# A change to a kernel

A Trainium2 kernel in raw Bass. Each change is traced through the code before it is run; then its result is given, and at the end why.

## The inputs

The reference program's inputs, by name, type and shape:

~~~text
x: float32 [2, 256, 128]
ctx_1024: float32 [2, 512, 128]
mask_BxSxS2_bk1: bool [2, 256, 512]
L0_attn_ln1_g: float32 [128]
L0_attn_ln1_b: float32 [128]
L0_attn_ln_g: float32 [128]
L0_attn_ln_b: float32 [128]
L0_attn_w1_w: float32 [128, 128]
L0_attn_w1_b: float32 [128]
L0_attn_v1_w: float32 [128, 128]
L0_attn_v1_b: float32 [128]
L0_attn_w2_w: float32 [128, 128]
L0_attn_w2_b: float32 [128]
L0_attn_conv_w: float32 [128, 1, 3]
L0_attn_dt_w: float32 [128, 128]
L0_attn_dt_b: float32 [128]
L0_attn_Bp_w: float32 [128, 16]
L0_attn_Bp_b: float32 [16]
L0_attn_Cp_w: float32 [128, 16]
L0_attn_Cp_b: float32 [16]
L0_attn_A_log: float32 [128, 16]
L0_attn_D_p: float32 [128]
L0_attn_ln2_g: float32 [128]
L0_attn_ln2_b: float32 [128]
L0_attn_ff1_w: float32 [128, 384]
L0_attn_ff1_b: float32 [384]
L0_attn_ff2_w: float32 [384, 128]
L0_attn_ff2_b: float32 [128]
L0_xattn_cos: float32 [512, 32]
L0_xattn_sin: float32 [512, 32]
L0_xattn_ln_lat_g: float32 [128]
L0_xattn_ln_lat_b: float32 [128]
L0_xattn_ln_ctx_g: float32 [128]
L0_xattn_ln_ctx_b: float32 [128]
L0_xattn_Wq: float32 [128, 1024]
L0_xattn_Wkv: float32 [128, 2048]
L0_xattn_Wo: float32 [1024, 128]
L0_xattn_bo: float32 [128]
L0_ffn_router_w: float32 [8, 128]
L0_ffn_expert_w1: float32 [8, 512, 128]
L0_ffn_expert_w2: float32 [8, 128, 512]
L1_attn_Wd_q_w: float32 [128, 64]
L1_attn_Wd_q_b: float32 [64]
L1_attn_Wu_q_w: float32 [64, 128]
L1_attn_Wu_q_b: float32 [128]
L1_attn_Wq_r_w: float32 [64, 128]
L1_attn_Wq_r_b: float32 [128]
L1_attn_Wk_r_w: float32 [128, 128]
L1_attn_Wk_r_b: float32 [128]
L1_attn_Wd_kv_w: float32 [128, 64]
L1_attn_Wd_kv_b: float32 [64]
L1_attn_Wu_k_w: float32 [64, 128]
L1_attn_Wu_k_b: float32 [128]
L1_attn_Wu_v_w: float32 [64, 128]
L1_attn_Wu_v_b: float32 [128]
L1_attn_Wo_w: float32 [128, 128]
L1_attn_Wo_b: float32 [128]
L1_xattn_Wq: float32 [128, 16, 8]
L1_xattn_bq: float32 [16, 8]
L1_xattn_Wk: float32 [128, 16, 8]
L1_xattn_bk: float32 [16, 8]
L1_xattn_Wv: float32 [128, 16, 8]
L1_xattn_bv: float32 [16, 8]
L1_xattn_Wo: float32 [16, 8, 128]
L1_xattn_bo: float32 [128]
L1_ffn_gate_w: float32 [32, 128]
L1_ffn_e_bias: float32 [32]
L1_ffn_up_w: float32 [32, 64, 128]
L1_ffn_down_w: float32 [32, 128, 64]
L1_ffn_shared_up_w: float32 [256, 128]
L1_ffn_shared_down_w: float32 [128, 256]
~~~

## The kernel

This version passes the check below. Parts that the changes do not touch are left out, as marked.

~~~python
from contextlib import ExitStack
import numpy as np
from concourse import mybir
P = 128
D = 128
B, T = 2, 256
N = B * T
NJ = N // P
CS = 512
NC_TILES = B * CS // P
STATE = 16
GD = P // STATE
NG = D // GD
H = 16
DH0 = 64
DH = 8
NPAIR = H // 2
HB = H // 2
NB = 2 * B
FF = 3
E0, F0 = 8, 512 // P
E1, I1 = 32, 64
C1 = E1 * I1 // P
SH = 256 // P
PARTS = 3
STACK = PARTS * PARTS * DH
EPS = 1e-5
CLIP = 11.0
BIG = 2.0 ** 100
FAR = 3.0e38
VEC = {}
# ... lines 32 to 38 left out
NVEC = sum(w for _, w in VEC.values())
ROWV = ("ln1_g", "ln1_b", "w2_b", "ff2_b", "bo0", "Wu_v_b", "Wo_b", "bv", "bo1")
NORMS = ("ln1", "ln", "ctx", "ln2", "post0", "lat", "post1", "post2", "post3", "post4", "post5")
def program(nc, a, out):
    f32, bf16, u8 = mybir.dt.float32, mybir.dt.bfloat16, mybir.dt.uint8
    ALU, ACT, AX = mybir.AluOpType, mybir.ActivationFunctionType, mybir.AxisListType
    ctx = ExitStack()
    with ctx:
        def sb(name, shape, dt=f32):
            return ctx.enter_context(nc.sbuf_tensor(name, shape, dt))
        def sem(name):
            return ctx.enter_context(nc.semaphore(name))
        def region(name, words):
            t = sb(name, [P, words])
            def take(at, shape, dt=f32):
                n = int(np.prod(shape[1:])) // {f32: 1, bf16: 2, u8: 4}[dt]
                piece = t[0:shape[0], at:at + n]
                names = "abcde"[:len(shape) - 1]
                piece = piece if dt == f32 else piece.bitcast(dt)
                if len(shape) == 2:
                    return piece
                return piece.rearrange(f"p ({' '.join(names)}) -> p {' '.join(names)}",
                                       **dict(zip(names[1:], shape[2:])))
            return take
# ... lines 63 to 69 left out
        w_a1 = sb("w_a1", [P, 2 * 64 + 3 * P])
        w_u1 = sb("w_u1", [P, 3, P])
        rope1 = sb("rope1", [P, 2, T])
        w_x1 = sb("w_x1", [P, 4, D])
# ... lines 74 to 77 left out
        sel = region("sel", 1024)
        sel_g = sel(0, [P, NG, P], bf16)
        sel_e = sel(0, [PARTS * E1, C1, P], bf16)
        attn_w = region("attn_w", 5 * 8 * P)
# ... lines 82 to 87 left out
        qs = late(0, [STACK + PARTS, H, N], bf16)
# ... lines 89 to 94 left out
        cmf = late(4096, [E1, 2, N])
        def v(name, i=0, rows=P):
            at = VEC[name][0] + i
            return vec[0:rows, at:at + 1]
        def rv4(name):
            return rowv[:, ROWV.index(name):ROWV.index(name) + 1, :].broadcast_to([P, NJ, D])
# ... lines 101 to 128 left out
        ctx_r = region("ctx_r", 3 * 1024)
        rope0 = ctx_r(0, [P, 2, CS])
        cxnT = ctx_r(1024, [P, B * CS])
        cx = ctx_r(2048, [P, NC_TILES, D])
        parts1 = {"qa": ctx_r(0, [P, PARTS, N], bf16), "ka": ctx_r(768, [P, PARTS, N], bf16),
                  "qx": ctx_r(0, [P, PARTS, N], bf16), "kx": ctx_r(1536, [P, PARTS, B * CS], bf16)}
        cxT = ctx_r(2048, [P, B * CS])
        kT0 = big1(0, [P, 2, B * CS])
        kt1 = big1(2048, [P, 2, CS])
        kt2 = big1(3072, [P, 2, CS])
        qT0 = big1(4096, [P, 2, N])
        ex = big1(5120, [P, 3, 1024])
# ... lines 141 to 153 left out
        ks = {"a": big2(0, [P, H, N], bf16), "x": big1(0, [P, H, B * CS], bf16)}
# ... lines 155 to 175 left out
        cmb = sb("cmb", [P, NJ, E1])
        hh = big2(0, [P, C1, N])
        hsh = big1(0, [P, SH, N])
        ps = ctx.enter_context(nc.psum_tensor("ps", [P, 8, 512], f32))
        LAST = {"a": "k", "x": "q"}
        scr = {k: nc.dram_tensor(f"parts_{k}", [PARTS, 1 if k[0] == LAST[k[1]] else PARTS, P, w],
                                 bf16, kind="Internal").ap()
               for k, w in (("qa", N), ("ka", N), ("qx", N), ("kx", B * CS))}
        ld = {k: sem(f"loaded_{k}") for k in (
            "x", "vec", "rowv", "ident", "mix", "sel", "cx", "cxT", "ff", "rope0", "x0", "e0", "a1",
            "x1", "mask", "e1", "ones_a", "ones_x")}
        norm_var = sem("norm_var")
        norm_rstd = sem("norm_rstd")
        norm_out = sem("norm_out")
        consts = sem("consts")
        dve_own, act_own, pool_own = sem("dve_own"), sem("act_own"), sem("pool_own")
        S = {k: sem(k) for k in (
# ... lines 193 to 203 left out
            "g1_ps", "g1_exp", "cmb_done", "cmbT_ps", "cms_done", "up1_ps", "relu_done", "cb_ps",
            "h1_done", "sq_even", "sq_odd", "y1_ps", "rope_signed", "ones")}
        for L in "ax":
            for k in ("q_parts", "k_parts", "q_scr", "k_scr", "stack0", "stack1", "smax_ps",
                      "redmax", "mT_ps", "nm_done", "nm_stack0", "nm_stack1", "s_ps", "e_exp", "e_used", "o_sb",
                      "oT_ps", "o_norm", "aT_ps", "aT_done", "y_ps"):
                S[f"{L}_{k}"] = sem(f"{L}_{k}")
        def normed_tiles(name, j=None):
            tiles = [NC_TILES if n == "ctx" else NJ for n in NORMS[:NORMS.index(name) + 1]]
            return sum(tiles) if j is None else sum(tiles[:-1]) + j + 1
        def own(eng, chain):
            count = [0]
            def link(ins):
                count[0] += 1
                ins.then_inc(chain, 1)
                eng.wait_ge(chain, count[0])
            return link
        ORDER = [4 * (s % 4) + s // 4 for s in range(NG)]
        KEYS = {"a": T, "x": CS}
        MT_BANK = (4, 7, 7, 7)
        AHEAD = {"a": 12, "x": 16}
        def row_steps(L):
            return 2 * HB * KEYS[L] // 512
        def row_bank(L, m):
            return 6 + m % 2 if m >= row_steps(L) + AHEAD[L] else m % 4
        def rows_beside(L, n):
            m = row_steps(L) + AHEAD[L] + 2 * n
            return [(i,) + divmod(i, row_steps(L)) for i in (m, m + 1) if i < NB * row_steps(L)]
        def last_rows(L, n):
            for _, k, i in rows_beside(L, n):
                if i == row_steps(L) - 1:
                    return [k]
            return []
        UP1 = (2, 3, 0, 1)
        def hidden(m):
            return hsh[:, m, :] if m < SH else hh[:, m - SH, :]
        block = ctx.enter_context(nc.Block())
        def stack(eng, L, which, b):
            dst, w = (qs, T) if which == "q" else (ks[L], KEYS[L])
            rows = scr[which + L].rearrange("x y (d h) t -> (x y d) h t", h=H)
            last = which == LAST[L]
            eng.wait_ge(S[f"{L}_{which}_scr"], 16 if last else 16 * PARTS)
            copies = PARTS if last else 1
            for i in range(copies):
                n = STACK // copies
                eng.dma_start(dst[i * n:(i + 1) * n, :, b * w:(b + 1) * w],
                              rows[:, :, b * w:(b + 1) * w]).then_inc(S[f"{L}_stack{b}"], 16)
        @block.sync
        def _(sp):
            sp.dma_start(x[:], a["x"]).then_inc(ld["x"], 16)
# ... lines 254 to 256 left out
            sp.dma_start(w_mix[:], a["w_mix"]).then_inc(ld["mix"], 16)
            sp.dma_start(sel_g[:], a["sel_g"]).then_inc(ld["sel"], 16)
            sp.dma_start(sel_y[:], a["sel_y"]).then_inc(ld["sel"], 16)
            sp.dma_start(cx[:], a["cx"]).then_inc(ld["cx"], 16)
            sp.dma_start(w_ff[:], a["w_ff"]).then_inc(ld["ff"], 16)
            sp.dma_start(w_x1[:], a["w_x1"]).then_inc(ld["x1"], 16)
            sp.dma_start(rope0[:], a["rope0"]).then_inc(ld["rope0"], 16)
            sp.dma_start(w_x0[:], a["w_x0"]).then_inc(ld["x0"], 16)
            sp.dma_start(neg_i[:], a["neg_i"]).then_inc(ld["mask"], 16)
            sp.dma_start(w_r0[:], a["w_r0"]).then_inc(ld["e0"], 16)
            sp.dma_start(w_up0[:], a["w_up0"]).then_inc(ld["e0"], 16)
            sp.dma_start(w_dn0[:], a["w_dn0"]).then_inc(ld["e0"], 16)
            sp.dma_start(w_a1[:], a["w_a1"]).then_inc(ld["a1"], 16)
            sp.dma_start(w_u1[:], a["w_u1"]).then_inc(ld["a1"], 16)
            sp.dma_start(rope1[:], a["rope1"]).then_inc(ld["a1"], 16)
            sp.dma_start(w_g1[:], a["w_g1"]).then_inc(ld["e1"], 16)
            sp.dma_start(w_sh[:], a["w_sh"]).then_inc(ld["e1"], 16)
            sp.dma_start(eb[:], a["eb"].partition_broadcast(P)).then_inc(ld["e1"], 16)
            def park(L, which):
                s = f"{L}_{which}"
                sp.wait_ge(S[f"{s}_parts"], 1)
                for i in range(1 if which == LAST[L] else PARTS):
                    sp.dma_start(scr[which + L][:, i].rearrange("p r t -> r p t"),
                                 parts1[which + L]).then_inc(S[f"{s}_scr"], 16)
            def spread_max(L):
                for k in range(NB):
                    b, h0 = k // 2, HB * (k % 2)
                    sp.wait_ge(S[f"{L}_nm_done"], k + 1)
                    for i in range(PARTS):
                        sp.dma_start(qs[STACK + i:STACK + i + 1, h0:h0 + HB, b * T:(b + 1) * T],
                                     nmp[:, k % 2, i, :]).then_inc(S[f"{L}_nm_stack{k % 2}"], 16)
            sp.wait_ge(S["cxnT_ps"], 2)
            sp.dma_start(cxT, a["cxT"]).then_inc(ld["cxT"], 16)
            sp.wait_ge(S["y0_ps"], 1)
            sp.dma_start(mq8, a["mq8"]).then_inc(ld["mask"], 16)
            sp.dma_start(mk8, a["mk8"]).then_inc(ld["mask"], 16)
            sp.dma_start(ks["a"][STACK:STACK + PARTS, :, :], a["ones"][:, :, 0:N]
                         ).then_inc(ld["ones_a"], 16)
            sp.dma_start(w_up1, a["w_up1"]).then_inc(ld["e1"], 16)
            sp.dma_start(w_dn1, a["w_dn1"]).then_inc(ld["e1"], 16)
            park("x", "k")
            sp.wait_ge(S["dn0_ps"], E0)
            sp.dma_start(ks["x"][STACK:STACK + PARTS, :, :], a["ones"]).then_inc(ld["ones_x"], 16)
            for b in range(B):
                stack(sp, "x", "k", b)
            park("a", "q")
            stack(sp, "a", "q", 0)
            park("a", "k")
            stack(sp, "a", "k", 0)
            spread_max("a")
            sp.wait_ge(S["a_s_ps"], B * (H // 4) * (T // P))
            park("x", "q")
            stack(sp, "x", "q", 0)
            spread_max("x")
            sp.wait_ge(S["x_s_ps"], B * (H // 4) * (CS // P))
            sp.dma_start(sel_e, a["sel_e"]).then_inc(ld["e1"], 16)
            sp.wait_ge(norm_out, normed_tiles(NORMS[-1]))
            sp.dma_start(out, normed[:]).then_inc(S["stored"], 16)
# ... lines 315 to 326 left out
            def root(name):
                k = NORMS.index(name)
                nt = NC_TILES if name == "ctx" else NJ
                pool.wait_ge(norm_var, k + 1)
                link(nc.gpsimd.tensor_scalar(vareps[:, 0:nt], meanvar[:, k, 0:nt, 1], EPS, None,
                                             ALU.add))
                nc.gpsimd.tensor_tensor(rstd[:, k, 0:nt], vareps[:, 0:nt], neghalf[:, 0:nt],
                                        ALU.pow).then_inc(norm_rstd, 1)
                pool.wait_ge(norm_rstd, k + 1)
# ... lines 336 to 353 left out
            def rotated0(c, b):
                n = B * c + b
                pool.wait_ge(S["k0_mul"], 2 * n + 2)
                if c >= 2:
                    pool.wait_ge(S["s0_ps"], 4 * (c - 1))
                nc.gpsimd.tensor_tensor(kT0[:, c % 2, b * CS:(b + 1) * CS], kt1[:, n % 2, :],
                                        kt2[:, n % 2, :], ALU.add).then_inc(S["k0_done"], 1)
# ... lines 361 to 402 left out
        def _(act):
            link = own(act, act_own)
            def to_cols(dst, bank, ready, done, scale=None, bias=None, n=1):
                act.wait_ge(S[ready], n)
                if scale is None:
                    nc.scalar.activation(dst, ps[:, bank, :], ACT.Copy).then_inc(S[done], 1)
                else:
                    nc.scalar.activation(dst, ps[:, bank, :], ACT.Identity, scale=scale,
                                         bias=bias).then_inc(S[done], 1)
# ... lines 412 to 442 left out
            for i in range(2):
                to_cols(cxnT[:, i * 512:(i + 1) * 512], 6 + i, "cxnT_ps", "cxnT_done",
                        v("ctx_g"), v("ctx_b"), i + 1)
            def evac0(c, kind):
                if kind == "q":
                    act.wait_ge(S["q0_ps"], c + 1)
# ... lines 449 to 488 left out
            for i in range(2):
                act.wait_ge(S["kx_ps"], i + 1)
                nc.scalar.activation(kxf[:, i * 512:(i + 1) * 512], ps[:, 4 + i, :], ACT.Identity,
                                     bias=v("bk")).then_inc(S["kx_done"], 1)
            to_cols(xT[:], 0, "xT_ps", "xT_done", n=4)
            act.wait_ge(S["r0_max"], 1)
# ... lines 495 to 505 left out
            nc.scalar.activation(latent, ps[:, 1, :], ACT.Identity, bias=v("Wd_b")
                                 ).then_inc(S["cdown_done"], 1)
            def attend(L):
                nk = KEYS[L] // P
                scale = 1.0 / float(np.sqrt(np.float32(H + 64 + 64))) if L == "a" else 1.0
                for n in range(B * (H // 4) * nk):
                    act.wait_ge(S[f"{L}_s_ps"], n + 1)
                    if n >= 3:
                        act.wait_ge(S[f"{L}_e_used"], n - 2)
                    nc.scalar.activation(ex1[:, n % 3, :].rearrange("p (r n) -> p r n", r=2),
                                         ps[:, 2 * (n % 2):2 * (n % 2) + 2, :], ACT.Exp, scale=scale
                                         ).then_inc(S[f"{L}_e_exp"], 1)
                act.wait_ge(S[f"{L}_aT_ps"], 1)
                nc.scalar.activation(aoT1[:], ps[:, 6, :], ACT.Copy).then_inc(S[f"{L}_aT_done"], 1)
            stack(act, "a", "q", 1)
            stack(act, "a", "k", 1)
            attend("a")
            to_cols(xT[:], 0, "xT_ps", "xT_done", n=6)
            stack(act, "x", "q", 1)
            attend("x")
            to_cols(xT[:], 0, "xT_ps", "xT_done", n=7)
            act.wait_ge(S["g1_ps"], 1)
            nc.scalar.activation(lg1[:, 0], ps[:, 1, 0:NJ * E1].rearrange("p (j e) -> p j e", j=NJ),
                                 ACT.Exp, scale=-1.0).then_inc(S["g1_exp"], 1)
            for m in range(SH + C1):
                act.wait_ge(S["up1_ps"], m + 1)
                if m >= 4 and m % 2:
# ... lines 533 to 540 left out
        def _(dve):
            link = own(dve, dve_own)
            def layernorm(name, src, dst, meanwhile=None):
                k = NORMS.index(name)
                nt = src.shape[1]
# ... lines 546 to 560 left out
            def split(src, parts, rest, done):
                link(nc.vector.tensor_copy(parts[0], src))
                link(nc.vector.tensor_tensor(rest, src, parts[0], ALU.subtract))
                link(nc.vector.tensor_copy(parts[1], rest))
                nc.vector.tensor_tensor(parts[2], rest, parts[1], ALU.subtract).then_inc(done, 1)
# ... lines 566 to 626 left out
            def rotary(c, b):
                n = B * c + b
                for i, dst in enumerate((kt1, kt2)):
                    dve.wait_ge(S["k0_ps"], 2 * n + i + 1)
                    if n >= 2:
                        dve.wait_ge(S["k0_done"], n - 1)
                    nc.vector.tensor_tensor(dst[:, n % 2, :], ps[:, 6 + i, :], rope0[:, i, :],
                                            ALU.mult).then_inc(S["k0_mul"], 1)
            for b in range(B):
                rotary(0, b)
            def add_and_norm(bank, ready, n, res, name, meanwhile=None):
                dve.wait_ge(S[ready], n)
                dve.wait_ge(S["res_ready"], res)
                link(nc.vector.tensor_tensor(flat(summed), ps[:, bank, :], flat(resid), ALU.add))
                layernorm(name, summed[:], x, meanwhile)
            add_and_norm(4, "ff2_ps", 1, 2, "post0", lambda: rotary(1, 0))
            def normed0(c, b):
                dve.wait_ge(S["o0_ps"], 2 * c + b + 1)
                dst = aoT[:, c, b * T:(b + 1) * T]
                link(nc.vector.reciprocal(dst, ps[:, 4 + b, T:2 * T]))
                nc.vector.tensor_tensor(dst, ps[:, 4 + b, 0:T], dst, ALU.mult
                                        ).then_inc(S["o0_norm"], 1)
# ... lines 649 to 687 left out
            for e in range(E0):
# ... lines 689 to 696 left out
                if e == 0:
                    dve.wait_ge(ld["mask"], 48)
                    nc.vector.tensor_scalar(mq[:], mq8[:], -BIG, None, ALU.mult
                                            ).then_inc(S["mask_done"], 1)
# ... lines 701 to 707 left out
            def values_of(L):
                return v1[L][:, :, 0:H * 2 * DH].rearrange("p j (h w) -> p j h w", h=H)[:, :, :, 0:DH]
            def rotated(i, banks, biases, dst, done):
                dve.wait_ge(S["qa_ps"], i + 1)
                cos = rope1[:, 0:1, :].broadcast_to([P, B, T])
# ... lines 713 to 718 left out
                link(nc.vector.scalar_tensor_tensor(dtmp[:, 2, :], ps[:, banks[0], :], v(biases[0]),
                                                    dtmp[:, 0, :], ALU.add, ALU.add))
                nc.vector.tensor_tensor(dst, dtmp[:, 2, :], dtmp[:, 1, :], ALU.add).then_inc(done, 1)
                dve.wait_ge(done, i + 1)
            dve.wait_ge(S["ones"], 1)
# ... lines 724 to 740 left out
            def row_max(L, m, k, i):
# ... lines 742 to 747 left out
                if L == "x":
                    nc.vector.tensor_tensor_reduce(ps[:, bank, :], ps[:, bank, :],
                                                   mq[:, 2 * b + q, :], 1.0, -FAR, ALU.add, ALU.max,
                                                   dst).then_inc(S[f"{L}_redmax"], 1)
                else:
                    nc.vector.tensor_reduce(
                        dst, ps[:, bank, :].rearrange("p (h k) -> p h k", h=heads), AX.X, ALU.max
                    ).then_inc(S[f"{L}_redmax"], 1)
            def minus_max(L, k):
                m = k % 2
                dve.wait_ge(S[f"{L}_mT_ps"], k + 1)
                if k >= 2:
                    dve.wait_ge(S[f"{L}_nm_stack{m}"], 16 * PARTS * (k // 2))
                link(nc.vector.tensor_scalar(nm[:, m, 0, :], ps[0:HB, MT_BANK[k], 0:T], -1.0, None,
                                             ALU.mult))
                split(nm[:, m, 0, :], [nmp[:, m, i, :] for i in range(3)],
                      nm[:, m, 1, :], S[f"{L}_nm_done"])
            def attend(L, factor):
                nk = KEYS[L] // P
                for m in range(row_steps(L) + AHEAD[L]):
                    k, i = divmod(m, row_steps(L))
                    row_max(L, m, k, i)
                    if i == row_steps(L) - 1:
                        minus_max(L, k)
                for n in range(B * 4 * nk):
                    for m, k, i in rows_beside(L, n):
                        row_max(L, m, k, i)
                    if n % nk == nk - 1:
                        i = n // nk
                        b, g = divmod(i, H // 4)
                        dve.wait_ge(S[f"{L}_e_used"], n + 1)
                        nc.vector.tensor_copy(og[:, g, b * T:(b + 1) * T], ps[:, 4 + i % 2, 0:T]
                                              ).then_inc(S[f"{L}_o_sb"], 1)
                    for k in last_rows(L, n):
                        minus_max(L, k)
                for g in range(H // 4):
                    dve.wait_ge(S[f"{L}_oT_ps"], g + 1)
                    t = ps[:, 6 + g % 2, :].rearrange("p (j h r) -> p j h r", j=NJ, h=4)
                    rd = rden[:, :, 4 * g:4 * g + 4]
                    link(nc.vector.reciprocal(rd, t[:, :, :, DH]))
                    if factor != 1.0:
                        link(nc.vector.tensor_scalar(rd, rd, factor, None, ALU.mult))
                    for j in range(NJ):
                        ins = nc.vector.tensor_tensor(
                            ao1[:, j, 4 * g:4 * g + 4, :], t[:, j, :, 0:DH],
                            rden[:, j, 4 * g:4 * g + 4].rearrange("p (h o) -> p h o", o=1)
                            .broadcast_to([P, 4, DH]), ALU.mult)
                    ins.then_inc(S[f"{L}_o_norm"], 1)
            attend("a", 1.0)
            add_and_norm(7, "a_y_ps", 1, 4, "post3")
            dve.wait_ge(S["qx_ps"], 1)
            nc.vector.tensor_scalar(qf[:, 0, :], ps[:, 4, :], v("bq"), None, ALU.add
                                    ).then_inc(S["qx_done"], 1)
            dve.wait_ge(S["qx_done"], 1)
            dve.wait_ge(S["a_q_scr"], 16 * PARTS)
            split(qf[:, 0, :], [parts1["qx"][:, i, :] for i in range(3)], cv[:, 0, :], S["x_q_parts"])
            attend("x", 1.0 / float(np.sqrt(np.float32(DH))))
            add_and_norm(7, "x_y_ps", 1, 5, "post4")
            dve.wait_ge(S["g1_exp"], 1)
            link(nc.vector.tensor_scalar(lg1[:, 1], lg1[:, 0], 1.0, None, ALU.add))
            link(nc.vector.reciprocal(lg1[:, 2], lg1[:, 1]))
            dve.wait_ge(ld["e1"], 16 * 6)
            link(nc.vector.tensor_tensor(lg1[:, 3], lg1[:, 2],
                                         eb[:, :].rearrange("p (o e) -> p o e", o=1)
# ... lines 812 to 872 left out
        def _(pe):
            def mm(o, lhsT, rhs, start=True, stop=True, shared=False):
                return nc.tensor.matmul(o, lhsT, rhs, start=start, stop=stop, skip_group_check=shared)
            def to_cols(bank, src, done, norm=None):
                for j in range(NJ):
                    if norm:
                        pe.wait_ge(norm_out, normed_tiles(norm, j))
                    ins = nc.tensor.transpose(ps[:, bank, j * P:(j + 1) * P], src[:, j, :], ident[:])
                ins.then_inc(S[done], 1)
            def to_rows(bank, cols, w, done):
                for j in range(NJ):
                    for c, (lhs, rhs) in enumerate(zip(cols, w)):
                        ins = mm(ps[:, bank, j * D:(j + 1) * D], lhs[:, j * P:(j + 1) * P], rhs,
                                 c == 0, c == len(w) - 1)
                ins.then_inc(S[done], 1)
# ... lines 888 to 899 left out
            mm(ps[:, 5, :], w_mix[:, 4, :], xc[:]).then_inc(S["BC_ps"], 1)
            pe.wait_ge(ld["sel"], 32)
            pe.wait_ge(S["delta_parts"], 1)
            pe.wait_ge(S["gate_done"], 1)
            def y_of(s0):
                pe.wait_ge(S["hC_done"], s0 + 4)
                if s0 == 0:
                    pe.wait_ge(S["BC_done"], 2)
                for q in range(4):
                    ins = mm(ps[32 * q:32 * q + 32, 4, :], sel_y[:, s0 // 4, :],
                             hC[:, (s0 + q) % 8, :], s0 == 0, s0 == NG - 4)
                ins.then_inc(S["y_ps"], 1)
# ... lines 912 to 928 left out
            def project0(c, step):
                if step < 2:
                    n = B * c + step
                    for i in range(2):
                        if n:
                            pe.wait_ge(S["k0_mul"], 2 * (n - 1) + i + 1)
                        if step == 0:
                            pe.wait_ge(S["v0_done"], 2 * (c if c >= 2 else c + 1))
                            if c >= 2:
                                pe.wait_ge(S["q0_done"], c)
# ... lines 939 to 947 left out
            def values0(c, i):
                for k in range(4):
                    t = 4 * i + k
                    ins = mm(ps[:, 7 - i, k * P:(k + 1) * P], cxnT[:, t * P:(t + 1) * P],
                             w_x0[:, c, 2, :])
                ins.then_inc(S["v0_ps"], 1)
# ... lines 954 to 970 left out
            def logits0(n):
                c, u = divmod(n, 4)
                b, s = divmod(u, 2)
                if n >= 2:
                    pe.wait_ge(S["e0_exp"], n - 1)
                for r in range(2):
                    for k in range(2):
                        at = b * CS + (2 * s + k) * P
                        ins = mm(ps[:, 2 * (n % 2) + r, k * T:(k + 1) * T],
                                 kT0[64 * r:64 * r + 64, c % 2, at:at + P],
                                 qT0[64 * r:64 * r + 64, c % 2, b * T:(b + 1) * T])
                ins.then_inc(S["s0_ps"], 1)
            def mix0(n):
                c, u = divmod(n, 4)
                b, s = divmod(u, 2)
                pe.wait_ge(S["e0_clip"], n + 1)
                if s == 0 and c:
                    pe.wait_ge(S["o0_norm"], 2 * (c - 1) + b + 1)
                for k in range(2):
                    for r in range(2):
                        e = ex[:, n % 3, r * 512 + k * T:r * 512 + (k + 1) * T]
                        ins = mm(ps[64 * r:64 * r + 64, 4 + b, 0:T],
                                 v0[:, c % 2, 4 * b + 2 * s + k, r, :], e, s == k == 0, False, True)
                ins.then_inc(S["e0_used"], 1)
            def output0(c):
                pe.wait_ge(S["o0_norm"], 2 * (c + 1))
                if c == 0:
                    pe.wait_ge(S["v0_done"], 2 * NPAIR)
                for j in range(NJ):
                    ins = mm(ps[:, 6, j * D:(j + 1) * D], aoT[:, c, j * P:(j + 1) * P],
                             w_x0[:, c, 4, :], c == j == 0, c == NPAIR - 1 and j == NJ - 1, True)
                return ins
            def denominators0(c, b):
                pe.wait_ge(S["e0_tot"], 2 * c + b + 1)
                for r in range(2):
                    ins = mm(ps[64 * r:64 * r + 64, 4 + b, T:2 * T], ones0,
                             etot[:, b, r * T:(r + 1) * T], False, True, True)
                ins.then_inc(S["o0_ps"], 1)
# ... lines 1009 to 1041 left out
            output0(NPAIR - 1).then_inc(S["y0_ps"], 1)
            pe.wait_ge(ld["x1"], 16)
            pe.wait_ge(ld["cxT"], 16)
            for i in range(2):
# ... lines 1046 to 1060 left out
            def up0(e):
                for c in range(F0):
                    n = F0 * e + c
                    if n >= 3:
                        pe.wait_ge(S["up0_act"], n - 2)
                    mm(ps[:, n % 3, :], w_up0[:, e, c * P:(c + 1) * P], xT[:]
                       ).then_inc(S["up0_ps"], 1)
# ... lines 1068 to 1078 left out
            pe.wait_ge(S["xT_done"], 5)
            mm(ps[:, 1, :], w_a1[:, 0:128], xT[:]).then_inc(S["cdown_ps"], 1)
            pe.wait_ge(S["vx_done"], 2)
            for i in range(2):
# ... lines 1083 to 1091 left out
            ins.then_inc(S["va_ps"], 1)
            def attend(L):
                heads, nk = 512 // KEYS[L], KEYS[L] // P
                pe.wait_ge(S[f"{L}_stack0"], 16 * (1 + PARTS))
                pe.wait_ge(ld[f"ones_{L}"], 16)
                def rows(m, k, i):
                    b = k // 2
                    q, h0 = divmod(i * heads, HB)
                    h0 += HB * (k % 2)
                    j = 2 * b + q
                    bank = row_bank(L, m)
                    if m >= 4:
                        pe.wait_ge(S[f"{L}_redmax"], m - (1 if bank >= 6 else 3))
                    if bank == 7:
                        pe.wait_ge(S[f"{L}_nm_done"], k)
                    if k == NB // 2 and i == 0:
                        pe.wait_ge(S[f"{L}_stack1"], 16 * (1 + PARTS))
                    for h in range(heads):
                        ins = mm(ps[:, bank, h * KEYS[L]:(h + 1) * KEYS[L]],
                                 qs[0:STACK, h0 + h, j * P:(j + 1) * P],
                                 ks[L][0:STACK, h0 + h, b * KEYS[L]:(b + 1) * KEYS[L]])
                    ins.then_inc(S[f"{L}_smax_ps"], 1)
                def max_cols(k):
                    b, h0 = k // 2, HB * (k % 2)
                    pe.wait_ge(S[f"{L}_redmax"], (k + 1) * row_steps(L))
                    for q in range(2):
                        ins = nc.tensor.transpose(ps[0:HB, MT_BANK[k], q * P:(q + 1) * P],
                                                  mx[L][:, 2 * b + q, h0:h0 + HB], ident[:])
                    ins.then_inc(S[f"{L}_mT_ps"], 1)
                def logits(n):
                    b, g, k = n // (4 * nk), n // nk % 4, n % nk
                    if n >= 2:
                        pe.wait_ge(S[f"{L}_e_exp"], n - 1)
                    if g % 2 == 0 and k == 0:
                        pe.wait_ge(S[f"{L}_nm_stack{g // 2}"], 16 * PARTS * (b + 1))
                    rows = STACK + PARTS
                    for r in range(2):
                        bank = 2 * (n % 2) + r
                        for i in range(2):
                            h = 4 * g + 2 * r + i
                            ins = mm(ps[:, bank, i * T:(i + 1) * T],
                                     ks[L][0:rows, h, b * KEYS[L] + k * P:b * KEYS[L] + (k + 1) * P],
                                     qs[0:rows, h, b * T:(b + 1) * T], L == "a" or i == 0, L == "a", L == "x")
                        if L == "x":
                            for i in range(2):
                                ins = mm(ps[:, bank, i * T:(i + 1) * T], neg_i[:], mk[:, b, k, :],
                                         False, i == 1, True)
                    ins.then_inc(S[f"{L}_s_ps"], 1)
                def values(n):
# ... lines 1141 to 1147 left out
                    for r in range(4):
                        ins = mm(ps[32 * r:32 * r + 32, 4 + i % 2, 0:T],
                                 v1[L][:, b * nk + k, 2 * DH * (4 * g + r):2 * DH * (4 * g + r) + 32],
                             ex1[:, n % 3, r * T:(r + 1) * T],
                                 k == 0, k == nk - 1)
                    ins.then_inc(S[f"{L}_e_used"], 1)
                total = B * 4 * nk
                for m in range(row_steps(L) + AHEAD[L]):
                    k, i = divmod(m, row_steps(L))
                    rows(m, k, i)
                    if i == row_steps(L) - 1:
                        max_cols(k)
                pe.wait_ge(S[f"{L}_redmax"], row_steps(L) + AHEAD[L])
                logits(0)
                for n in range(total):
                    if n + 1 < total:
                        logits(n + 1)
                    for m, k, i in rows_beside(L, n):
                        rows(m, k, i)
                    values(n)
                    for k in last_rows(L, n):
                        max_cols(k)
                pe.wait_ge(S[f"{L}_nm_done"], NB)
                for g in range(4):
                    pe.wait_ge(S[f"{L}_o_sb"], 4 + g + 1)
# ... lines 1173 to 1189 left out
            pe.wait_ge(S["xT_done"], 6)
            mm(ps[:, 4, :], w_x1[:, 0, :], xT[:]).then_inc(S["qx_ps"], 1)
            pe.wait_ge(S["mask_done"], 2)
            pe.wait_ge(S["vx_done"], 2)
            attend("x")
            to_cols(0, x, "xT_ps", "post4")
            pe.wait_ge(ld["e1"], 96)
            pe.wait_ge(S["xT_done"], 7)
            for j in range(NJ):
                ins = mm(ps[:, 1, j * E1:(j + 1) * E1], xT[:, j * P:(j + 1) * P], w_g1[:])
            ins.then_inc(S["g1_ps"], 1)
            def up1(m):
                if m == 3:
                    pe.wait_ge(S["g1_exp"], 1)
                if m >= 4:
                    pe.wait_ge(S["relu_done"], m - 3)
                w = w_sh[:, m, :] if m < SH else w_up1[:, m - SH, :]
                mm(ps[:, UP1[m % 4], :], w, xT[:]).then_inc(S["up1_ps"], 1)
            def down1(m):
                w = w_sh[:, SH + m, :] if m < SH else w_dn1[:, m - SH, :]
                for j in range(NJ):
                    ins = mm(ps[:, 7, j * D:(j + 1) * D], hidden(m)[:, j * P:(j + 1) * P], w,
                             m == j == 0, m == SH + C1 - 1 and j == NJ - 1, True)
                return ins
            EARLY = 12
# ... lines 1215 to 1233 left out
                    pe.wait_ge(S["h1_done"], c)
                    ins = down1(SH + c - 1)
            ins.then_inc(S["y1_ps"], 1)
_BY_D = np.arange(P).reshape(H, DH).T.reshape(-1)
def _constants():
    bf16 = mybir.dt.np(mybir.dt.bfloat16)
    p = np.arange(P)
    c = {"ident": np.eye(P, dtype=np.float32), "neg_i": (-BIG * np.eye(P)).astype(bf16)}
    sel = np.zeros((P, NG, P))
    for g in range(NG):
        sel[g * GD + p // STATE, g, p] = 1
    c["sel_g"] = sel.astype(bf16)
    sel = np.zeros((P, NG // 4, 32), np.float32)
    for i in range(NG // 4):
        sel[p, i, GD * i + p // STATE] = 1
    c["sel_y"] = sel
    sel = np.zeros((PARTS, E1, C1, P))
    for i in range(C1):
        sel[:, 2 * i + p // I1, i, p] = 1
    c["sel_e"] = sel.reshape(PARTS * E1, C1, P).astype(bf16)
    c["ones"] = np.ones((PARTS, H, B * CS), bf16)
    ids = np.arange(D // 2, dtype=np.float32)
    theta = np.float32(10000.0) ** (np.float32(-2.0) * ids) / np.float32(D // 2)
    r = np.arange(T, dtype=np.float32)[None, :] * theta[:, None].astype(np.float32)
    cos, sin = np.repeat(np.cos(r), 2, 0), np.repeat(np.sin(r), 2, 0)
    sign = np.where(p % 2 == 0, -1.0, 1.0)[:, None]
    c["rope1"] = np.stack([cos, sin * sign], 1).astype(np.float32)[_BY_D]
    c["rope_sign"] = np.where(p % DH0 < DH0 // 2, -1.0, 1.0).astype(np.float32)[:, None]
    return c
def _layout(i):
    c = _constants()
    i = {k: np.asarray(x) for k, x in i.items()}
    L0, X0, F, L1, X1, F1 = (lambda k, q=q: i[q + k] for q in (
        "L0_attn_", "L0_xattn_", "L0_ffn_", "L1_attn_", "L1_xattn_", "L1_ffn_"))
    col = lambda x: x.reshape(-1, 1)
    by_d = lambda x: x[_BY_D].reshape(-1, 1)
    half = np.arange(P) ^ (DH0 // 2)
    pair = np.arange(P) ^ 1
    a_log = L0("A_log")
    cols = {
        "w1_b": col(L0("w1_b")), "v1_b": col(L0("v1_b")), "ln_g": col(L0("ln_g")),
        "ln_b": col(L0("ln_b")), "conv": L0("conv_w")[:, 0, :], "dt_b": col(L0("dt_b")),
        "Bp_b": col(np.tile(L0("Bp_b"), GD)), "Cp_b": col(np.tile(L0("Cp_b"), GD)),
        "A_log": a_log.reshape(NG, P).T, "D_p": col(L0("D_p")),
        "ln2_g": col(L0("ln2_g")), "ln2_b": col(L0("ln2_b")), "ff1_b": L0("ff1_b").reshape(FF, P).T,
        "lat_g": col(X0("ln_lat_g")), "lat_b": col(X0("ln_lat_b")), "ctx_g": col(X0("ln_ctx_g")),
        "ctx_b": col(X0("ln_ctx_b")), "rope_sign": c.pop("rope_sign"),
        "Wd_b": col(np.concatenate([L1("Wd_q_b"), L1("Wd_kv_b")])),
        "Wu_q_b": by_d(L1("Wu_q_b")), "Wq_r_b": by_d(L1("Wq_r_b")),
        "Wq_s_b": by_d(L1("Wq_r_b")[pair]), "Wu_k_b": by_d(L1("Wu_k_b")),
        "Wk_r_b": by_d(L1("Wk_r_b")), "Wk_s_b": by_d(L1("Wk_r_b")[pair]),
        "bq": by_d(X1("bq").reshape(-1)), "bk": by_d(X1("bk").reshape(-1)),
    }
    chunks = lambda w: w.reshape(-1, P, w.shape[-1]).transpose(1, 0, 2)
    a = dict(c)
    a["vec"] = np.concatenate([cols[k] for k in VEC], 1)
    a["rowv"] = np.stack([L0("ln1_g"), L0("ln1_b"), L0("w2_b"), L0("ff2_b"), X0("bo"), L1("Wu_v_b"),
                          L1("Wo_b"), X1("bv").reshape(D), X1("bo")])
    a["x"] = i["x"].reshape(NJ, P, D).transpose(1, 0, 2)
    a["cx"] = i["ctx_1024"].reshape(NC_TILES, P, D).transpose(1, 0, 2)
    a["cxT"] = i["ctx_1024"].reshape(B * CS, D).T
    a["w_mix"] = np.stack([L0("w1_w"), L0("v1_w"), L0("dt_w"), np.tile(L0("Bp_w"), (1, GD)),
                           np.tile(L0("Cp_w"), (1, GD)), L0("w2_w")], 1)
    a["w_ff"] = np.concatenate([L0("ff1_w").reshape(D, FF, P), chunks(L0("ff2_w"))], 1)
    a["rope0"] = np.stack([np.tile(X0("cos").T, (4, 1)), np.tile(X0("sin").T, (4, 1))], 1)
    wk, wv = X0("Wkv")[:, :1024].reshape(D, NPAIR, P), X0("Wkv")[:, 1024:].reshape(D, NPAIR, P)
    a["w_x0"] = np.stack([wk, wk[:, :, half], wv, X0("Wq").reshape(D, NPAIR, P), chunks(X0("Wo"))], 2)
    a["w_r0"] = F("router_w").T
    a["w_up0"] = F("expert_w1").transpose(2, 0, 1)
    a["w_dn0"] = F("expert_w2").reshape(E0, D, F0, P).transpose(3, 0, 2, 1)
    a["w_a1"] = np.concatenate([L1("Wd_q_w"), L1("Wd_kv_w"), L1("Wk_r_w")[:, _BY_D],
                                L1("Wk_r_w")[:, pair][:, _BY_D],
                                L1("Wo_w")], 1)
    a["w_u1"] = np.concatenate([
        np.stack([L1("Wu_q_w")[:, _BY_D], L1("Wq_r_w")[:, _BY_D], L1("Wq_r_w")[:, pair][:, _BY_D]], 1),
        np.stack([L1("Wu_k_w")[:, _BY_D], L1("Wu_v_w"), np.zeros_like(L1("Wu_v_w"))], 1)])
    a["w_x1"] = np.stack([X1("Wq").reshape(D, D)[:, _BY_D], X1("Wk").reshape(D, D)[:, _BY_D], X1("Wv").reshape(D, D),
                          X1("Wo").reshape(D, D)], 1)
    mask = i["mask_BxSxS2_bk1"]
    a["mq8"] = mask.reshape(NJ, P, CS).transpose(1, 0, 2)
    a["mk8"] = mask.reshape(B, T, CS // P, P).transpose(3, 0, 2, 1)
    a["w_g1"] = F1("gate_w").T
    a["eb"] = F1("e_bias")
    a["w_up1"] = F1("up_w").reshape(C1, P, D).transpose(2, 0, 1)
    a["w_dn1"] = F1("down_w").transpose(0, 2, 1).reshape(C1, P, D).transpose(1, 0, 2)
    a["w_sh"] = np.concatenate([F1("shared_up_w").reshape(SH, P, D).transpose(2, 0, 1),
                                chunks(F1("shared_down_w").T)], 1)
    return {k: np.ascontiguousarray(x) for k, x in a.items()}
def kernel(**inputs):
    import concourse.bacc as bacc
    from concourse.bass_utils import run_bass_kernel_spmd
    nc = bacc.Bacc("TRN2", target_bir_lowering=False, num_devices=1)
    arrays = _layout(inputs)
    aps = {k: nc.dram_tensor(f"in_{k}", x.shape, mybir.dt.from_np(x.dtype), kind="ExternalInput").ap()
           for k, x in arrays.items()}
    out = nc.dram_tensor("out", (P, NJ, D), mybir.dt.float32, kind="ExternalOutput").ap()
    program(nc, aps, out)
    r = run_bass_kernel_spmd(nc, [{f"in_{k}": x for k, x in arrays.items()}], core_ids=[0])
    return r.results[0]["out"].transpose(1, 0, 2).reshape(B, T, D)
~~~

## The check

Each version is built for the chip and then run in the instruction-level simulator with its race detector on. The run must end, and the outputs must be finite and agree with the reference within bounds. A version can fail by a data race, a semaphore race, a deadlock, NaN or inf, wrong values, a read of memory that it has not written, or a refusal by the build. The simulator fills memory that was never written with NaN and refuses most reads of bytes that still belong to an earlier tile.

## Change 1, to the kernel above

~~~diff
--- before.py
+++ after.py
@@ -132,6 +132,7 @@
         cx = ctx_r(2048, [P, NC_TILES, D])
         parts1 = {"qa": ctx_r(0, [P, PARTS, N], bf16), "ka": ctx_r(768, [P, PARTS, N], bf16),
                   "qx": ctx_r(0, [P, PARTS, N], bf16), "kx": ctx_r(1536, [P, PARTS, B * CS], bf16)}
+        sel_s = attn_w(2 * C1 * P, [P, 4, PARTS, STACK], bf16)
         cxT = ctx_r(2048, [P, B * CS])
         kT0 = big1(0, [P, 2, B * CS])
         kt1 = big1(2048, [P, 2, CS])
@@ -178,12 +179,12 @@
         hsh = big1(0, [P, SH, N])
         ps = ctx.enter_context(nc.psum_tensor("ps", [P, 8, 512], f32))
         LAST = {"a": "k", "x": "q"}
-        scr = {k: nc.dram_tensor(f"parts_{k}", [PARTS, 1 if k[0] == LAST[k[1]] else PARTS, P, w],
-                                 bf16, kind="Internal").ap()
-               for k, w in (("qa", N), ("ka", N), ("qx", N), ("kx", B * CS))}
+        SPREADS = B * H // 2
+        scr = {k: nc.dram_tensor(f"parts_{k}", [P, PARTS, w], bf16, kind="Internal").ap()
+               for k, w in (("qa", N), ("kx", B * CS))}
         ld = {k: sem(f"loaded_{k}") for k in (
             "x", "vec", "rowv", "ident", "mix", "sel", "cx", "cxT", "ff", "rope0", "x0", "e0", "a1",
-            "x1", "mask", "e1", "ones_a", "ones_x")}
+            "x1", "mask", "e1", "ones_a", "ones_x", "sel_s")}
         norm_var = sem("norm_var")
         norm_rstd = sem("norm_rstd")
         norm_out = sem("norm_out")
@@ -204,7 +205,7 @@
             "g1_ps", "g1_exp", "cmb_done", "cmbT_ps", "cms_done", "up1_ps", "relu_done", "cb_ps",
             "h1_done", "sq_even", "sq_odd", "y1_ps", "rope_signed", "ones")}
         for L in "ax":
-            for k in ("q_parts", "k_parts", "q_scr", "k_scr", "stack0", "stack1", "smax_ps",
+            for k in ("q_parts", "k_parts", "scr", "stack", "spread_ps", "spread", "smax_ps",
                       "redmax", "mT_ps", "nm_done", "nm_stack0", "nm_stack1", "s_ps", "e_exp", "e_used", "o_sb",
                       "oT_ps", "o_norm", "aT_ps", "aT_done", "y_ps"):
                 S[f"{L}_{k}"] = sem(f"{L}_{k}")
@@ -238,16 +239,13 @@
         def hidden(m):
             return hsh[:, m, :] if m < SH else hh[:, m - SH, :]
         block = ctx.enter_context(nc.Block())
-        def stack(eng, L, which, b):
-            dst, w = (qs, T) if which == "q" else (ks[L], KEYS[L])
-            rows = scr[which + L].rearrange("x y (d h) t -> (x y d) h t", h=H)
-            last = which == LAST[L]
-            eng.wait_ge(S[f"{L}_{which}_scr"], 16 if last else 16 * PARTS)
-            copies = PARTS if last else 1
-            for i in range(copies):
-                n = STACK // copies
-                eng.dma_start(dst[i * n:(i + 1) * n, :, b * w:(b + 1) * w],
-                              rows[:, :, b * w:(b + 1) * w]).then_inc(S[f"{L}_stack{b}"], 16)
+        def stack(eng, L, pieces):
+            eng.wait_ge(S[f"{L}_scr"], 16)
+            key, dst = ("qa", qs) if L == "a" else ("kx", ks["x"])
+            for c in pieces:
+                eng.dma_start(dst[DH * c:DH * c + DH, :, :],
+                              scr[key][:, c // PARTS, :].rearrange("(h d) t -> d h t", d=DH)
+                              ).then_inc(S[f"{L}_stack"], 16)
         @block.sync
         def _(sp):
             sp.dma_start(x[:], a["x"]).then_inc(ld["x"], 16)
@@ -273,11 +271,8 @@
             sp.dma_start(w_sh[:], a["w_sh"]).then_inc(ld["e1"], 16)
             sp.dma_start(eb[:], a["eb"].partition_broadcast(P)).then_inc(ld["e1"], 16)
             def park(L, which):
-                s = f"{L}_{which}"
-                sp.wait_ge(S[f"{s}_parts"], 1)
-                for i in range(1 if which == LAST[L] else PARTS):
-                    sp.dma_start(scr[which + L][:, i].rearrange("p r t -> r p t"),
-                                 parts1[which + L]).then_inc(S[f"{s}_scr"], 16)
+                sp.wait_ge(S[f"{L}_{which}_parts"], 1)
+                sp.dma_start(scr[which + L], parts1[which + L]).then_inc(S[f"{L}_scr"], 16)
             def spread_max(L):
                 for k in range(NB):
                     b, h0 = k // 2, HB * (k % 2)
@@ -292,21 +287,16 @@
             sp.dma_start(mk8, a["mk8"]).then_inc(ld["mask"], 16)
             sp.dma_start(ks["a"][STACK:STACK + PARTS, :, :], a["ones"][:, :, 0:N]
                          ).then_inc(ld["ones_a"], 16)
+            sp.dma_start(sel_s, a["sel_s"]).then_inc(ld["sel_s"], 16)
             sp.dma_start(w_up1, a["w_up1"]).then_inc(ld["e1"], 16)
             sp.dma_start(w_dn1, a["w_dn1"]).then_inc(ld["e1"], 16)
             park("x", "k")
             sp.wait_ge(S["dn0_ps"], E0)
             sp.dma_start(ks["x"][STACK:STACK + PARTS, :, :], a["ones"]).then_inc(ld["ones_x"], 16)
-            for b in range(B):
-                stack(sp, "x", "k", b)
+            stack(sp, "x", range(0, 9))
             park("a", "q")
-            stack(sp, "a", "q", 0)
-            park("a", "k")
-            stack(sp, "a", "k", 0)
+            stack(sp, "a", range(0, 5))
             spread_max("a")
-            sp.wait_ge(S["a_s_ps"], B * (H // 4) * (T // P))
-            park("x", "q")
-            stack(sp, "x", "q", 0)
             spread_max("x")
             sp.wait_ge(S["x_s_ps"], B * (H // 4) * (CS // P))
             sp.dma_start(sel_e, a["sel_e"]).then_inc(ld["e1"], 16)
@@ -506,6 +496,14 @@
             nc.scalar.activation(latent, ps[:, 1, :], ACT.Identity, bias=v("Wd_b")
                                  ).then_inc(S["cdown_done"], 1)
             def attend(L):
+                dst = ks["a"] if L == "a" else qs
+                for n in range(SPREADS):
+                    b, h = divmod(2 * n, H)
+                    act.wait_ge(S[f"{L}_spread_ps"], n + 1)
+                    nc.scalar.activation(
+                        dst[0:STACK, h:h + 2, b * T:(b + 1) * T],
+                        ps[0:STACK, 5 + n % 2, :].rearrange("p (h t) -> p h t", h=2), ACT.Copy
+                    ).then_inc(S[f"{L}_spread"], 1)
                 nk = KEYS[L] // P
                 scale = 1.0 / float(np.sqrt(np.float32(H + 64 + 64))) if L == "a" else 1.0
                 for n in range(B * (H // 4) * nk):
@@ -517,11 +515,9 @@
                                          ).then_inc(S[f"{L}_e_exp"], 1)
                 act.wait_ge(S[f"{L}_aT_ps"], 1)
                 nc.scalar.activation(aoT1[:], ps[:, 6, :], ACT.Copy).then_inc(S[f"{L}_aT_done"], 1)
-            stack(act, "a", "q", 1)
-            stack(act, "a", "k", 1)
+            stack(act, "a", range(5, 9))
             attend("a")
             to_cols(xT[:], 0, "xT_ps", "xT_done", n=6)
-            stack(act, "x", "q", 1)
             attend("x")
             to_cols(xT[:], 0, "xT_ps", "xT_done", n=7)
             act.wait_ge(S["g1_ps"], 1)
@@ -799,7 +795,7 @@
             nc.vector.tensor_scalar(qf[:, 0, :], ps[:, 4, :], v("bq"), None, ALU.add
                                     ).then_inc(S["qx_done"], 1)
             dve.wait_ge(S["qx_done"], 1)
-            dve.wait_ge(S["a_q_scr"], 16 * PARTS)
+            dve.wait_ge(S["a_scr"], 16)
             split(qf[:, 0, :], [parts1["qx"][:, i, :] for i in range(3)], cv[:, 0, :], S["x_q_parts"])
             attend("x", 1.0 / float(np.sqrt(np.float32(DH))))
             add_and_norm(7, "x_y_ps", 1, 5, "post4")
@@ -1092,8 +1088,21 @@
             ins.then_inc(S["va_ps"], 1)
             def attend(L):
                 heads, nk = 512 // KEYS[L], KEYS[L] // P
-                pe.wait_ge(S[f"{L}_stack0"], 16 * (1 + PARTS))
-                pe.wait_ge(ld[f"ones_{L}"], 16)
+                heads_per_spread = 2 // heads
+                pe.wait_ge(ld["sel_s"], 16)
+                pe.wait_ge(S[f"{L}_{LAST[L]}_parts"], 1)
+                def spread(n):
+                    b, h = divmod(2 * n, H)
+                    at = 32 * (h // 4)
+                    if n >= 2:
+                        pe.wait_ge(S[f"{L}_spread"], n - 1)
+                    for r in range(2):
+                        for i in range(PARTS):
+                            ins = mm(ps[0:STACK, 5 + n % 2, r * T:(r + 1) * T],
+                                     sel_s[at:at + 32, h % 4 + r, i, :],
+                                     parts1[LAST[L] + L][at:at + 32, i, b * T:(b + 1) * T],
+                                     i == 0, i == PARTS - 1)
+                    ins.then_inc(S[f"{L}_spread_ps"], 1)
                 def rows(m, k, i):
                     b = k // 2
                     q, h0 = divmod(i * heads, HB)
@@ -1104,8 +1113,8 @@
                         pe.wait_ge(S[f"{L}_redmax"], m - (1 if bank >= 6 else 3))
                     if bank == 7:
                         pe.wait_ge(S[f"{L}_nm_done"], k)
-                    if k == NB // 2 and i == 0:
-                        pe.wait_ge(S[f"{L}_stack1"], 16 * (1 + PARTS))
+                    if i < HB // heads:
+                        pe.wait_ge(S[f"{L}_spread"], (b * H + h0) // 2 + 1)
                     for h in range(heads):
                         ins = mm(ps[:, bank, h * KEYS[L]:(h + 1) * KEYS[L]],
                                  qs[0:STACK, h0 + h, j * P:(j + 1) * P],
@@ -1152,12 +1161,20 @@
                                  k == 0, k == nk - 1)
                     ins.then_inc(S[f"{L}_e_used"], 1)
                 total = B * 4 * nk
+                for n in range(2):
+                    spread(n)
+                pe.wait_ge(S[f"{L}_stack"], 16 * PARTS * PARTS)
+                pe.wait_ge(ld[f"ones_{L}"], 16)
                 for m in range(row_steps(L) + AHEAD[L]):
                     k, i = divmod(m, row_steps(L))
                     rows(m, k, i)
+                    n, more = divmod(m + 1, heads_per_spread)
+                    if not more and n + 1 < SPREADS:
+                        spread(n + 1)
                     if i == row_steps(L) - 1:
                         max_cols(k)
                 pe.wait_ge(S[f"{L}_redmax"], row_steps(L) + AHEAD[L])
+                pe.wait_ge(S[f"{L}_spread"], SPREADS)
                 logits(0)
                 for n in range(total):
                     if n + 1 < total:
@@ -1234,7 +1251,6 @@
                     pe.wait_ge(S["h1_done"], c)
                     ins = down1(SH + c - 1)
             ins.then_inc(S["y1_ps"], 1)
-_BY_D = np.arange(P).reshape(H, DH).T.reshape(-1)
 def _constants():
     bf16 = mybir.dt.np(mybir.dt.bfloat16)
     p = np.arange(P)
@@ -1251,13 +1267,19 @@
     for i in range(C1):
         sel[:, 2 * i + p // I1, i, p] = 1
     c["sel_e"] = sel.reshape(PARTS * E1, C1, P).astype(bf16)
+    sel = np.zeros((P // DH, DH, 4, PARTS, PARTS, PARTS, DH))
+    for h in range(H):
+        for d in range(DH):
+            for i in range(PARTS):
+                sel[h, d, h % 4, i, :, i, d] = 1
+    c["sel_s"] = sel.reshape(P, 4, PARTS, STACK).astype(bf16)
     c["ones"] = np.ones((PARTS, H, B * CS), bf16)
     ids = np.arange(D // 2, dtype=np.float32)
     theta = np.float32(10000.0) ** (np.float32(-2.0) * ids) / np.float32(D // 2)
     r = np.arange(T, dtype=np.float32)[None, :] * theta[:, None].astype(np.float32)
     cos, sin = np.repeat(np.cos(r), 2, 0), np.repeat(np.sin(r), 2, 0)
     sign = np.where(p % 2 == 0, -1.0, 1.0)[:, None]
-    c["rope1"] = np.stack([cos, sin * sign], 1).astype(np.float32)[_BY_D]
+    c["rope1"] = np.stack([cos, sin * sign], 1).astype(np.float32)
     c["rope_sign"] = np.where(p % DH0 < DH0 // 2, -1.0, 1.0).astype(np.float32)[:, None]
     return c
 def _layout(i):
@@ -1266,7 +1288,6 @@
     L0, X0, F, L1, X1, F1 = (lambda k, q=q: i[q + k] for q in (
         "L0_attn_", "L0_xattn_", "L0_ffn_", "L1_attn_", "L1_xattn_", "L1_ffn_"))
     col = lambda x: x.reshape(-1, 1)
-    by_d = lambda x: x[_BY_D].reshape(-1, 1)
     half = np.arange(P) ^ (DH0 // 2)
     pair = np.arange(P) ^ 1
     a_log = L0("A_log")
@@ -1279,10 +1300,9 @@
         "lat_g": col(X0("ln_lat_g")), "lat_b": col(X0("ln_lat_b")), "ctx_g": col(X0("ln_ctx_g")),
         "ctx_b": col(X0("ln_ctx_b")), "rope_sign": c.pop("rope_sign"),
         "Wd_b": col(np.concatenate([L1("Wd_q_b"), L1("Wd_kv_b")])),
-        "Wu_q_b": by_d(L1("Wu_q_b")), "Wq_r_b": by_d(L1("Wq_r_b")),
-        "Wq_s_b": by_d(L1("Wq_r_b")[pair]), "Wu_k_b": by_d(L1("Wu_k_b")),
-        "Wk_r_b": by_d(L1("Wk_r_b")), "Wk_s_b": by_d(L1("Wk_r_b")[pair]),
-        "bq": by_d(X1("bq").reshape(-1)), "bk": by_d(X1("bk").reshape(-1)),
+        "Wu_q_b": col(L1("Wu_q_b")), "Wq_r_b": col(L1("Wq_r_b")),
+        "Wq_s_b": col(L1("Wq_r_b")[pair]), "Wu_k_b": col(L1("Wu_k_b")), "Wk_r_b": col(L1("Wk_r_b")),
+        "Wk_s_b": col(L1("Wk_r_b")[pair]), "bq": col(X1("bq")), "bk": col(X1("bk")),
     }
     chunks = lambda w: w.reshape(-1, P, w.shape[-1]).transpose(1, 0, 2)
     a = dict(c)
@@ -1301,13 +1321,12 @@
     a["w_r0"] = F("router_w").T
     a["w_up0"] = F("expert_w1").transpose(2, 0, 1)
     a["w_dn0"] = F("expert_w2").reshape(E0, D, F0, P).transpose(3, 0, 2, 1)
-    a["w_a1"] = np.concatenate([L1("Wd_q_w"), L1("Wd_kv_w"), L1("Wk_r_w")[:, _BY_D],
-                                L1("Wk_r_w")[:, pair][:, _BY_D],
+    a["w_a1"] = np.concatenate([L1("Wd_q_w"), L1("Wd_kv_w"), L1("Wk_r_w"), L1("Wk_r_w")[:, pair],
                                 L1("Wo_w")], 1)
     a["w_u1"] = np.concatenate([
-        np.stack([L1("Wu_q_w")[:, _BY_D], L1("Wq_r_w")[:, _BY_D], L1("Wq_r_w")[:, pair][:, _BY_D]], 1),
-        np.stack([L1("Wu_k_w")[:, _BY_D], L1("Wu_v_w"), np.zeros_like(L1("Wu_v_w"))], 1)])
-    a["w_x1"] = np.stack([X1("Wq").reshape(D, D)[:, _BY_D], X1("Wk").reshape(D, D)[:, _BY_D], X1("Wv").reshape(D, D),
+        np.stack([L1("Wu_q_w"), L1("Wq_r_w"), L1("Wq_r_w")[:, pair]], 1),
+        np.stack([L1("Wu_k_w"), L1("Wu_v_w"), np.zeros_like(L1("Wu_v_w"))], 1)])
+    a["w_x1"] = np.stack([X1("Wq").reshape(D, D), X1("Wk").reshape(D, D), X1("Wv").reshape(D, D),
                           X1("Wo").reshape(D, D)], 1)
     mask = i["mask_BxSxS2_bk1"]
     a["mq8"] = mask.reshape(NJ, P, CS).transpose(1, 0, 2)
~~~

### Trace

1. The diff, hunk by hunk.
- New `sel_s = attn_w(2 * C1 * P, [P, 4, PARTS, STACK], bf16)`.
- `scr` shrinks to "qa" and "kx", shaped `[P, PARTS, w]`; `SPREADS` is added; `ld["sel_s"]` is added.
- Semaphores `q_scr, k_scr, stack0, stack1` become `scr, stack, spread_ps, spread`.
- `stack` copies 8-row pieces into `qs` (a) or `ks["x"]` (x); `park` is one DMA.
- SP: loads `sel_s`, drops the `ka` and `qx` parks and the `a_s_ps` wait.
- ACT: 16 copies from banks 5 and 6 into `ks["a"]` or `qs`.
- DVE: `a_q_scr` 48 becomes `a_scr` 16.
- PE: `spread`, new waits in `rows`, and a wait before `logits(0)`.
- Host: `_BY_D` order removed; `sel_s` built.

2. Space of `sel_s`. C1 = 32·64/128 = 16, so it starts at word 4096. It takes 4·3·72/2 = 432 words, ending at 4528 of the region's 5120. `w_up1` and `w_dn1` take 16·128 = 2048 words each, so 4096 together if packed from 0. Their declarations lie in left-out lines. `w_x0`, which is [P, 8, 5, 128] = 5120 words, fits this region exactly; its last reader is `output0(NPAIR - 1)`, which increments `y0_ps`, and SP waits for `y0_ps` before loading `sel_s`. Could `mq8` and `mk8` (512 words each) sit at 4096 too? They are also loaded after `y0_ps`, without `[:]`, and their declarations are unprinted. This stays an open risk, not a finding.

3. Host layout. Partition is now h·8 + d. `sel[h, d, h % 4, i, :, i, d] = 1` gives row (x, y=i, d) the part y of the selected head. `stack` gives piece c part `c // PARTS`, that is x. The products over 9 pieces therefore pair every x with every y. The q and k weights, biases and `rope1` all lose `_BY_D` together, and `pair` is taken in natural order, so the rotary partner stays right. `bq` and `bk` pass through `reshape(-1, 1)`, which flattens them. The v weights were never permuted. Each output row has exactly one nonzero term among three bf16 matmuls into fp32, so the copy back to bf16 is exact.

4. Spread matmuls. For n=0: h=0, at=0, `sel_s[0:32, 0 + r, i]` selects heads 0 and 1. For n=1: h=2, at=0, columns 2 and 3. For n=7: h=14, at=96, columns 2 and 3. For n=15: b=1, h=14. Both operands are bf16 and start at the same partition 0/32/64/96. Output is [72, 256], two per 512-word bank. The second group's start clears bits of the bank, not data, and the first group has already closed. Closed.

5. Banks in the first loop. `rows` with m below `row_steps + AHEAD` uses m % 4, banks 0 to 3. `max_cols` uses 4 for k=0 and 7 for k=1; for "a" m ends at 19 (k=2, i=3), for "x" at 31 (k=1, i=15). Spread owns 5 and 6. Reuse of a spread bank needs `spread >= n - 1`, which is the copy of n-2: exactly the bank's previous tenant. This also keeps two different row tiles from being in one bank unsynchronised. Later `values` writes 4 and 5 and late rows write 6 and 7; `pe.wait_ge(S[f"{L}_spread"], SPREADS)` stands before `logits(0)`, so banks 5 and 6 are empty by then.

6. What stood in banks 5 and 6 before? For "x", `o_sb`, the oT reads and the aT read belong to attend("a"); DVE reaches `x_q_parts` only after `a_y_ps` and `post3`, which follow them. The PE wait on `a_aT_done` is in left-out lines. For "a", among the tenants are the kx evacuation and the banks of `rotated`, whose numbers are not printed. The k rotation is finished before `a_k_parts`. Whether a va copy on bank 5 or 6 comes after the k split cannot be read.

7. Are all spreads issued, and in time? For "a", heads=2, so `heads_per_spread`=1: m=0 issues spread(2), m=13 issues spread(15). For "x" it is 2: m=1 issues spread(2), m=27 issues spread(15). Rows for "a": m=0 needs 1, m=3 (h0=6) needs 4, issued after m=1; m=8 needs 5; m=16 needs 9; m=19 (b=1, h0=6) needs 12. Rows for "x": m=1 needs 1, m=4 needs 3, issued after m=1; m=16 needs 5. Steps with i at or past `HB // heads` reread the same heads for the second q block, already waited for. Every needed spread precedes its reader in PE order.

8. Could ACT and PE block each other? ACT reaches the 16 copies after `stack(act, "a", range(5, 9))`, which needs only `a_scr` 16, from SP's `park("a", "q")`. SP reaches it after `dn0_ps`, `x_scr` and the x stack, none of which depends on attend. PE issues spread 0 and 1 before waiting `a_stack` 144 = 5·16 + 4·16. For "x", 9·16 = 144 from SP alone. No cycle appears.

9. Overwrites of `qs` by the x spread. The old SP wait on `a_s_ps` is gone. ACT writes only after its own `attend("a")` has waited `a_aT_ps`, which PE raises after all a logits; the Trainium skill states that matmuls start and complete in program order. SP's `spread_max("x")` into rows 72..74 waits `x_nm_done`, which follows `x_mT_ps` on PE, again after the a logits. Ordered without the removed wait.

10. `parts1` lifetimes. `qx` takes words 0..768, on `qa`; DVE waits `a_scr` 16, the single DMA that reads `qa`. `ka` takes 768..1536 and is now read by PE through spread(15); no printed later writer touches it, since `qx` stops at 768 and `kx` starts at 1536. Views of `ctx_r` in left-out declarations are unknown. `split` increments done on its last instruction, with the earlier ones linked, so `a_k_parts` covers all three parts.

11. `ks["a"]` rows 0..71 are now written by ACT, rows 72..74 by the ones DMA: disjoint partitions. PE waits `ones_a` before rows and `spread` before each head. The bf16 ACT write goes to SBUF, so the four-byte PSUM write rule does not apply. `qs` rows for "a" come from nine pieces on two queues, and only the full total 144 is awaited, so completion order does not matter.

12. Semaphores: `spread_ps` is raised by PE only, `spread` by ACT only, `scr` by one DMA each; `sel_s` has its own. Six names per L replace six, plus one. Every printed use of the old names is changed; `e1` still totals 96.

13. Weighing. No fault follows from the printed lines. The riskiest new access is PE writing banks 5 and 6 before and during the row steps, closed by the `spread` waits at n-1 and at `SPREADS`. What remains is the unprinted tenancy of `attn_w` past word 4096 and of bank 5 or 6 at `a_k_parts`; either would show as a data race. The forecast is a pass.

Verdict before the run: it passes the check (chance of passing: 73 in 100).

### Result

The version passed the check.

## Why change 1 passed

A near version failed with a data race:

~~~text
PsumBankConflict: PSUM bank conflict (core 0): PE WRITE(ps) and the earlier Activation READ(ps) both use PSUM bank 6, partitions 0-31, and nothing orders them: the earlier instruction is Activation instruction #148 and engine PE is only synchronized with Activation instructions through #146.
Prior Instruction I-878 : ACT Activation wait:S[a_spread_ps]>=16 out=[dt.bfloat16@big2_set+7424:[[16384, 72], [512, 2], [1, 256]]] in=[dt.float32@ps_set+3072:[[4096, 72], [1, 512]], 0, 1, 0] func=ActivationFunctionType.Copy  update:S[a_spread]++1
[cut]
~~~

From that version to this one:

~~~diff
--- before.py
+++ after.py
@@ -1115,5 +1115,5 @@
                         pe.wait_ge(S[f"{L}_nm_done"], k)
                     if i < HB // heads:
-                        pe.wait_ge(S[f"{L}_spread"], HB // 2 * k + h0 % HB // 2 + 1)
+                        pe.wait_ge(S[f"{L}_spread"], (b * H + h0) // 2 + 1)
                     for h in range(heads):
                         ins = mm(ps[:, bank, h * KEYS[L]:(h + 1) * KEYS[L]],
@@ -1175,4 +1175,5 @@
                         max_cols(k)
                 pe.wait_ge(S[f"{L}_redmax"], row_steps(L) + AHEAD[L])
+                pe.wait_ge(S[f"{L}_spread"], SPREADS)
                 logits(0)
                 for n in range(total):
~~~

The change's easiest break is the hand-over of PSUM bank 6. ACT drains the spreads with `ps[0:STACK, 5 + n % 2, :]`, and PE afterwards gives banks 6 and 7 to late rows.

In the near version the last copy awaited before the first late row was the one needed by `spread(15)`: `spread >= 14`, which covers copies 0 to 13. The rows up to m=19 of "a" ask for at most 12. The first late row is m = 8 + 12 = 20, with k=2 and i=4. `if i < HB // heads` is then 4 < 4, false, so that row waits for no spread, and `row_bank` gives it bank 6. Copy 15 also reads bank 6.

The message fits. I-878 waits `S[a_spread_ps]>=16`, so it is copy 15 and Activation #148, while PE is synchronized only through #146, which is copy 13. The PE instruction is not named; row m=20 is the likely one.

`pe.wait_ge(S[f"{L}_spread"], SPREADS)` raises 14 to 16 before `logits(0)`, so every copy is finished before any late row. The rule is in the message and in the Trainium skill's PSUM page: engines must be ordered by bank and quadrant.

The other differing line is inert, since `HB // 2 * k + h0 % HB // 2 + 1` equals `(b * H + h0) // 2 + 1`.

On a chip. No chip run of this version is shown, and a pass in the simulator leaves that open.

The trace in hindsight. The forecast was right. Step 5 decided it: it named the reuse of banks 5 and 6 by `values` and late rows, and the `SPREADS` wait before `logits(0)`. Step 7's counts recompute correctly: 12 at m=19, and spread(15) issued at m=13 for "a" and m=27 for "x".

Step 12, "Six names per L replace six, plus one", is false: four names (`q_scr`, `k_scr`, `stack0`, `stack1`) give way to four, and `sel_s` is one further semaphore.

Steps 2, 6 and 10 left doubts on unprinted lines: tenants of `attn_w` past word 4096, of banks 5 and 6 before the first spreads, and of `ctx_r`. The passing run reports no conflict there. For bank 6 before the x spreads a printed line already helps: PE's `xT_done` 6 follows ACT's aT copy.

To carry over. When a staging loop borrows PSUM banks that a later phase reuses, check that the writer waits for the last drains: a wait of n-1 before reuse within the loop leaves the final two copies unawaited.
